# First version of a hand-synchronised kernel: conditioned adapter, top-2 expert routing, and a tiled expert and shared feed-forward with gather and scatter-add

A Trainium2 kernel in raw Bass, reviewed for correctness before it was run.

## The reference

~~~python
import numpy as np
import jax
import jax.numpy as jnp
def _softmax(x, axis=-1):
    return jax.nn.softmax(x, axis=axis)
def _gelu(x):
    return jax.nn.gelu(x, approximate=True)
def _silu(x):
    return jax.nn.silu(x)
def _sigmoid(x):
    return jax.nn.sigmoid(x)
def _layernorm(x, axis=-1, eps=1e-05):
    m = jnp.mean(x, axis=axis, keepdims=True)
    v = jnp.var(x, axis=axis, keepdims=True)
    return (x - m) / jnp.sqrt(v + eps)
def _scatter_add(tgt, idx, src, axis=0):
    return tgt.at[idx].add(src)
def _segment_sum(src, seg, n):
    return jax.ops.segment_sum(src, seg, n)
kernel_name = 'mk_adaln_ffn_d1_seqx_r8_0ed05b'
def setup_inputs(seed: int=0):
    np.random.seed(seed)
    _w = jnp.asarray
    def _rec_inputs():
        import jax
        import jax.numpy as jnp
        _rk = jax.random.key(seed)
        x = -0.000125 + 0.9999 * jax.random.normal(jax.random.fold_in(_rk, 1), (2, 512, 128), jnp.float32)
        _lenS = 512 - jax.random.randint(jax.random.fold_in(_rk, 7), (2,), 0, max(1, 512 // 4) + 1, jnp.int32)
        _lenS2 = 512 - jax.random.randint(jax.random.fold_in(_rk, 8), (2,), 0, max(1, 512 // 4) + 1, jnp.int32)
        cond_512 = 0.0061147 + 1.02565 * jax.random.normal(jax.random.fold_in(_rk, 11), (2, 64), jnp.float32)
        return (x, cond_512)
    x, cond_512 = _rec_inputs()
    def _L0_cond_setup():
        import jax, jax.numpy as jnp
        import numpy as np
        B, S, D, H, C = (8, 512, 128, 32, 64)
        INIT_RANGE = 0.01
        key = jax.random.key(seed)
        ks = jax.random.split(key, 6)
        return {'hidden_states': jax.random.normal(ks[0], (B, S, D), dtype=jnp.float32), 'conditions': jax.random.normal(ks[1], (B, C), dtype=jnp.float32), 'down_project': jax.random.normal(ks[2], (D, H), dtype=jnp.float32) * INIT_RANGE, 'down_gamma': jax.random.normal(ks[3], (C, H), dtype=jnp.float32), 'down_beta': jnp.zeros((C, H), dtype=jnp.float32), 'up_project': jax.random.normal(ks[4], (H, D), dtype=jnp.float32) * INIT_RANGE, 'up_gamma': jax.random.normal(ks[5], (C, D), dtype=jnp.float32), 'up_beta': jnp.zeros((C, D), dtype=jnp.float32)}
    _L0_cond_all = _L0_cond_setup()
    _L0_cond_in = {k: v for k, v in _L0_cond_all.items() if k in ('down_project', 'down_gamma', 'down_beta', 'up_project', 'up_gamma', 'up_beta')}
    del _L0_cond_all
    def _L0_ffn_setup():
        import jax, jax.numpy as jnp
        import numpy as np
        B, S, D, F, E, NS, K = (2, 128, 128, 512, 8, 8, 2)
        FS = F // NS
        key = jax.random.key(seed)
        ks = jax.random.split(key, 8)
        scale = 0.02
        return {'hidden_states': jax.random.normal(ks[0], (B, S, D), jnp.float32), 'gate_W': jax.random.normal(ks[1], (E, D), jnp.float32) * scale, 'w1_e': jax.random.normal(ks[2], (E, D, F), jnp.float32) * scale, 'w3_e': jax.random.normal(ks[3], (E, D, F), jnp.float32) * scale, 'w2_e': jax.random.normal(ks[4], (E, F, D), jnp.float32) * scale, 'w1_s': jax.random.normal(ks[5], (NS, D, FS), jnp.float32) * scale, 'w3_s': jax.random.normal(ks[6], (NS, D, FS), jnp.float32) * scale, 'w2_s': jax.random.normal(ks[7], (NS, FS, D), jnp.float32) * scale}
    _L0_ffn_all = _L0_ffn_setup()
    _L0_ffn_in = {k: v for k, v in _L0_ffn_all.items() if k in ('gate_W', 'w1_e', 'w3_e', 'w2_e', 'w1_s', 'w3_s', 'w2_s')}
    del _L0_ffn_all
    return {'x': x, 'cond_512': cond_512, 'L0_cond_down_project': _L0_cond_in['down_project'], 'L0_cond_down_gamma': _L0_cond_in['down_gamma'], 'L0_cond_down_beta': _L0_cond_in['down_beta'], 'L0_cond_up_project': _L0_cond_in['up_project'], 'L0_cond_up_gamma': _L0_cond_in['up_gamma'], 'L0_cond_up_beta': _L0_cond_in['up_beta'], 'L0_ffn_gate_W': _L0_ffn_in['gate_W'], 'L0_ffn_w1_e': _L0_ffn_in['w1_e'], 'L0_ffn_w3_e': _L0_ffn_in['w3_e'], 'L0_ffn_w2_e': _L0_ffn_in['w2_e'], 'L0_ffn_w1_s': _L0_ffn_in['w1_s'], 'L0_ffn_w3_s': _L0_ffn_in['w3_s'], 'L0_ffn_w2_s': _L0_ffn_in['w2_s']}
def reference(x, cond_512, L0_cond_down_project, L0_cond_down_gamma, L0_cond_down_beta, L0_cond_up_project, L0_cond_up_gamma, L0_cond_up_beta, L0_ffn_gate_W, L0_ffn_w1_e, L0_ffn_w3_e, L0_ffn_w2_e, L0_ffn_w1_s, L0_ffn_w3_s, L0_ffn_w2_s):
    import jax
    import jax.numpy as jnp
    def _L0_cond_ref(hidden_states, conditions, down_project, down_gamma, down_beta, up_project, up_gamma, up_beta):
        import jax, jax.numpy as jnp
        import numpy as np
        B, S, D, H, C = (8, 512, 128, 32, 64)
        INIT_RANGE = 0.01
        dg = conditions @ down_gamma
        db = conditions @ down_beta
        ug = conditions @ up_gamma
        ub = conditions @ up_beta
        w_down = down_project[None, :, :] * dg[:, None, :] + db[:, None, :]
        down = jnp.einsum('bsd,bdh->bsh', hidden_states, w_down)
        act = jax.nn.relu(down)
        w_up = up_project[None, :, :] * ug[:, None, :] + ub[:, None, :]
        up = jnp.einsum('bsh,bhd->bsd', act, w_up)
        return up + hidden_states
    def _L0_ffn_ref(hidden_states, gate_W, w1_e, w3_e, w2_e, w1_s, w3_s, w2_s):
        import jax, jax.numpy as jnp
        import numpy as np
        B, S, D, F, E, NS, K = (2, 128, 128, 512, 8, 8, 2)
        FS = F // NS
        b, s, d = hidden_states.shape
        e = gate_W.shape[0]
        flat = hidden_states.reshape(-1, d)
        T = flat.shape[0]
        logits = (flat @ gate_W.T).astype(jnp.float32)
        probs = jax.nn.softmax(logits, axis=-1)
        top_v, top_i = jax.lax.top_k(probs, K)
        gates = jnp.zeros((T, e), probs.dtype).at[jnp.arange(T)[:, None], top_i].set(top_v)
        g = jax.nn.silu(jnp.einsum('td,edf->etf', flat, w1_e))
        u = jnp.einsum('td,edf->etf', flat, w3_e)
        out_e = jnp.einsum('etf,efd->etd', g * u, w2_e)
        routed = jnp.einsum('te,etd->td', gates, out_e).reshape(b, s, d)
        gs = jax.nn.silu(jnp.einsum('bsd,ndf->nbsf', hidden_states, w1_s))
        us = jnp.einsum('bsd,ndf->nbsf', hidden_states, w3_s)
        shared = jnp.einsum('nbsf,nfd->bsd', gs * us, w2_s) / w1_s.shape[0]
        alpha = 0.5
        return alpha * shared + (1.0 - alpha) * routed
    x = x + _L0_ffn_ref(_L0_cond_ref(x, cond_512, L0_cond_down_project, L0_cond_down_gamma, L0_cond_down_beta, L0_cond_up_project, L0_cond_up_gamma, L0_cond_up_beta), L0_ffn_gate_W, L0_ffn_w1_e, L0_ffn_w3_e, L0_ffn_w2_e, L0_ffn_w1_s, L0_ffn_w3_s, L0_ffn_w2_s)
    return x
_drawn_inputs = setup_inputs
def setup_inputs(seed=0):
    import zlib
    import numpy as np
    out = dict(_drawn_inputs(seed))
    spreads = {'L0_cond_down_beta': (0.0, 0.1), 'L0_cond_up_beta': (0.0, 0.1)}
    factors = {}
    for name, (base, spread) in spreads.items():
        noise = np.random.default_rng([zlib.crc32(name.encode()), seed]).standard_normal(out[name].shape)
        drawn = base * np.exp(spread * noise) if base else spread * noise
        out[name] = jnp.asarray(drawn.astype(out[name].dtype))
    for name, factor in factors.items():
        out[name] = (out[name] * factor).astype(out[name].dtype)
    return out
~~~

## The kernel

A first version; none has passed the check yet.

The kernel computes the conditioned down/up adapter with a residual, routes each token to its top two of eight experts, and packs the routed tokens into 128-slot tiles by prefix sums and one-hot matmuls. The shared experts are folded into a ninth expert that covers eight further tiles. The 31 tiles run through a two-slot pipeline: indirect gather, transpose, gated layer 1, transpose, layer 2, indirect scatter-add into `out` or `sum_b`. Operands are split into high and low float32r parts to keep accuracy, and every engine is ordered by counted semaphores.

~~~python
from contextlib import ExitStack
import concourse.bass as bass
from concourse import mybir
F32 = mybir.dt.float32
F32R = mybir.dt.float32r
BF16 = mybir.dt.bfloat16
I32 = mybir.dt.int32
U32 = mybir.dt.uint32
ALU = mybir.AluOpType
ACT = mybir.ActivationFunctionType
AX = mybir.AxisListType.X
P = 128
TOPK = 2
def build(nc, x, x_cols, cond, mods, down_project, up_project, gate, w13, w2, out):
    B, S, D = x.shape
    C = cond.shape[0]
    H = down_project.shape[1]
    E = gate.shape[1]
    F = w13.shape[2] // 2
    T = B * S
    TT = T // P
    TB = S // P
    FC = F // P
    SHARED = E
    RT = TOPK * TT + E - 1
    NT = TT + RT
    RTP = RT + RT % 2
    ALPHA = 0.5
    GATE_SHARED = ALPHA / E
    M = mods.shape[1]
    assert D == P and F == 512 and NT == 31
    with ExitStack() as ctx:
        def sb(name, shape, dt=F32):
            return ctx.enter_context(nc.sbuf_tensor(name, shape, dt))
        def psum(name, shape, dt=F32):
            return ctx.enter_context(nc.psum_tensor(name, shape, dt))
        def sem(name):
            return ctx.enter_context(nc.semaphore(name))
        x2_rows = nc.dram_tensor("x2_rows", [T, D], F32, kind="Internal").ap()
        sum_b = nc.dram_tensor("sum_b", [T + P, D], F32, kind="Internal").ap()
        sums = [out, sum_b]
        raw = sb("raw", [P, 2, 3 * F])
        w13_hi = sb("w13_hi", [P, E + 1, 2 * F], F32R)
        w13_lo = sb("w13_lo", [P, E + 1, 2 * F], F32R)
        w2_parts = sb("w2_parts", [P, E + 1, FC, 2, D], F32R)
        xT = sb("xT", [P, T])
        x_tok = sb("x_tok", [P, TT, D])
        cond_sb = sb("cond_sb", [C, B])
        cond_wide = sb("cond_wide", [C, B, P])
        mods_sb = sb("mods_sb", [C, M])
        dp_sb = sb("dp_sb", [P, H])
        up_sb = sb("up_sb", [H, D])
        gate_sb = sb("gate_sb", [P, E])
        w_down = sb("w_down", [P, B, H])
        w_up = sb("w_up", [H, B, D])
        act_sb = sb("act_sb", [H, T])
        x2T = sb("x2T", [P, T])
        x2_tok = sb("x2_tok", [P, TT, D])
        ident = sb("ident", [P, P])
        zeros = sb("zeros", [P, (T + P) // P * D])
        desc = sb("desc", [P, E])
        thresholds = sb("thresholds", [P, TT])
        tile_iota = sb("tile_iota", [P, RTP])
        slot_iota = sb("slot_iota", [P, P])
        token_iota = sb("token_iota", [P, TT])
        dump_row = sb("dump_row", [P, 1])
        before = sb("before", [P, P], BF16)
        ones = sb("ones", [P, P], BF16)
        shifted = sb("shifted", [P, TT, E])
        exps = sb("exps", [P, TT, E])
        probs = sb("probs", [P, 2, TT, E])
        col = sb("col", [P, 6, TT])
        eq = sb("eq", [P, TT, E])
        cand = sb("cand", [P, TT, E])
        chosen = sb("chosen", [P, TOPK, TT, E])
        sel = sb("sel", [P, TT, E], BF16)
        pre = sb("pre", [P, 4, 4 + TT, E])
        filled = sb("filled", [P, E, TT])
        base = sb("base", [P, 4, 4 + E])
        rank = sb("rank", [P, TT, E])
        pos_all = sb("pos_all", [P, TOPK, TT, E])
        pos_f = sb("pos_f", [P, TOPK * TT])
        pos = sb("pos", [P, TOPK * TT], I32)
        in_tile = sb("in_tile", [P, TOPK * TT], I32)
        tile_at = sb("tile_at", [P, TOPK * TT], I32)
        hot_slot = sb("hot_slot", [P, TOPK * TT, P], F32R)
        hot_tile = sb("hot_tile", [P, TOPK * TT, RTP])
        payload = sb("payload", [P, TOPK * TT, 3], F32R)
        spread = sb("spread", [P, TOPK * TT, 3, RTP], F32R)
        slot_info = sb("slot_info", [P, 3, RTP])
        passed = sb("passed", [P, RTP, E])
        expert_of = sb("expert_of", [P, 2, RTP])
        empty = sb("empty", [P, RTP])
        src_f = sb("src_f", [P, RTP])
        dst_f = sb("dst_f", [P, RTP])
        src_idx = sb("src_idx", [P, TT + RTP], U32)
        dst_idx = sb("dst_idx", [P, TT + RTP], U32)
        slot_gate = sb("slot_gate", [P, TT + RTP])
        tile_expert = sb("tile_expert", [P, TT + RTP], I32)
        src_now = sb("src_now", [P, 2], U32)
        dst_now = sb("dst_now", [P, 2], U32)
        xg = sb("xg", [P, 2, D])
        xh = sb("xh", [P, 2, P], F32R)
        xl = sb("xl", [P, 2, P], F32R)
        silu = sb("silu", [P, 2, F])
        h = sb("h", [P, 2, F])
        hh = sb("hh", [P, 2, F], F32R)
        hl = sb("hl", [P, 2, F], F32R)
        y_main = sb("y_main", [P, 2, D])
        y = sb("y", [P, 2, D])
        gu = psum("gu", [P, 4, 512])
        hT = psum("hT", [P, 2, 512])
        px = psum("px", [P, 512])
        py = psum("py", [P, 512])
        loaded_small = sem("loaded_small")
        loaded_x = sem("loaded_x")
        loaded_rows = sem("loaded_rows")
        raw_loaded = [sem(f"raw_loaded{s}") for s in range(2)]
        consts = sem("consts")
        zeroed = sem("zeroed")
        sums_set = sem("sums_set")
        front = sem("front")
        front_pe = sem("front_pe")
        front_act = sem("front_act")
        prep_hi = sem("prep_hi")
        prep_lo = sem("prep_lo")
        x2_stored = sem("x2_stored")
        idx_copied = sem("idx_copied")
        gathered = [sem(f"gathered{s}") for s in range(2)]
        scattered = [sem(f"scattered{s}") for s in range(2)]
        xT_done = sem("xT_done")
        xh_done = sem("xh_done")
        xl_done = sem("xl_done")
        g_done = sem("g_done")
        u_done = sem("u_done")
        silu_done = sem("silu_done")
        h_done = sem("h_done")
        hT_done = sem("hT_done")
        hh_done = sem("hh_done")
        hl_done = sem("hl_done")
        y_done = sem("y_done")
        y_main_done = sem("y_main_done")
        y_out = sem("y_out")
        merged = sem("merged")
        front_all = sem("front_all")
        N_ZERO = 3
        FRONT_W = 4
        block = ctx.enter_context(nc.Block())
        def tile_loop(eng, first, last, step):
            n = (last - first + 1) // 2
            with eng.Fori(0, n) as i:
                for k in range(2):
                    step(2 * i + (first + k), i + (first + k) // 2, (first + k) % 2)
            if (last - first + 1) % 2:
                step(last, last // 2, last % 2)
        @block.sync
        def _(sp):
            sp.dma_start(cond_sb[:], cond).then_inc(loaded_small, 16)
            sp.dma_start(mods_sb[:], mods).then_inc(loaded_small, 16)
            sp.dma_start(dp_sb[:], down_project).then_inc(loaded_small, 16)
            sp.dma_start(up_sb[:], up_project).then_inc(loaded_small, 16)
            sp.dma_start(gate_sb[:], gate).then_inc(loaded_small, 16)
            sp.dma_start(xT[:], x_cols).then_inc(loaded_x, 16)
            sp.dma_start(x_tok[:], x.rearrange("b (j p) d -> p (b j) d", p=P)).then_inc(loaded_rows, 16)
            for n in range(E + 1):
                e = SHARED if n == 0 else n - 1
                if n >= 2:
                    sp.wait_ge(prep_lo, n - 1)
                sp.dma_start(raw[:, n % 2, 0:2 * F], w13[:, e]).then_inc(raw_loaded[n % 2], 16)
                sp.dma_start(raw[:, n % 2, 2 * F:3 * F], w2[:, e]).then_inc(raw_loaded[n % 2], 16)
                if n == 1:
                    sp.wait_ge(zeroed, 1)
                    sp.dma_start(out[0:T], x.rearrange("b s d -> (b s) d")).then_inc(sums_set, 16)
                    sp.dma_start(out[T:T + P], zeros[:, 0:D]).then_inc(sums_set, 16)
                    sp.dma_start(sum_b.rearrange("(p a) d -> p (a d)", p=P), zeros[:]).then_inc(sums_set, 16)
            sp.wait_ge(front, FRONT_W + 4)
            sp.dma_start(x2_rows.rearrange("(j p) d -> p j d", p=P), x2_tok[:]).then_inc(x2_stored, 16)
            sp.wait_ge(sums_set, 16 * 3)
            sp.wait_ge(x2_stored, 16)
        @block.gpsimd
        def _(pool):
            nc.gpsimd.memset(zeros[:], 0.0).then_inc(zeroed, 1)
            nc.gpsimd.memset(ident[:], 0.0).then_inc(consts, 1)
            nc.gpsimd.memset(before[:], 0.0).then_inc(consts, 1)
            nc.gpsimd.memset(ones[:], 1.0).then_inc(consts, 1)
            pool.wait_ge(consts, 3)
            nc.gpsimd.affine_select(out=ident[:], in_=ident[:], compare_op=ALU.not_equal, fill=1.0,
                                    base=0, pattern=[[-1, P]], channel_multiplier=1).then_inc(consts, 1)
            nc.gpsimd.affine_select(out=before[:], in_=before[:], compare_op=ALU.is_ge, fill=1.0,
                                    base=0, pattern=[[-1, P]], channel_multiplier=1).then_inc(consts, 1)
            for ap, pattern, start, per_partition in (
                (desc[:], [[-1, E]], E, 0),
                (thresholds[:], [[P, TT]], 0, 0),
                (tile_iota[:], [[1, RTP]], 0, 0),
                (slot_iota[:], [[1, P]], 0, 0),
                (token_iota[:], [[P, TT]], 1, 1),
                (dump_row[:], [[0, 1]], T + 1, 1),
                (src_idx[:, 0:TT], [[P, TT]], 0, 1),
                (dst_idx[:, 0:TT], [[P, TT]], 0, 1),
                (tile_expert[:, 0:TT], [[0, TT]], SHARED, 0),
            ):
                nc.gpsimd.iota(ap, pattern=pattern, base=start, channel_multiplier=per_partition,
                               allow_small_or_imprecise_dtypes=True).then_inc(consts, 1)
            nc.gpsimd.memset(slot_gate[:, 0:TT], GATE_SHARED).then_inc(consts, 1)
            def gather(t, half, s, count):
                nc.gpsimd.tensor_copy(src_now[:, s:s + 1], src_idx[:, bass.ds(t, 1)]).then_inc(idx_copied, 1)
                pool.wait_ge(idx_copied, count)
                nc.gpsimd.indirect_dma_start(
                    out=xg[:, s], out_offset=None, in_=x2_rows,
                    in_offset=bass.IndirectOffsetOnAxis(ap=src_now[:, s:s + 1], axis=0),
                ).then_inc(gathered[s], 16)
            def scatter(t, half, s, count, wait_previous=True):
                nc.gpsimd.tensor_copy(dst_now[:, s:s + 1], dst_idx[:, bass.ds(t, 1)]).then_inc(idx_copied, 1)
                pool.wait_ge(idx_copied, count)
                pool.wait_ge(y_out, t + 1)
                if wait_previous:
                    pool.wait_ge(scattered[s], 16 * half)
                nc.gpsimd.indirect_dma_start(
                    out=sums[s], out_offset=bass.IndirectOffsetOnAxis(ap=dst_now[:, s:s + 1], axis=0),
                    in_=y[:, s], in_offset=None, compute_op=ALU.add,
                ).then_inc(scattered[s], 16)
            pool.wait_ge(consts, 15)
            pool.wait_ge(x2_stored, 16)
            gather(0, 0, 0, 1)
            gather(1, 0, 1, 2)
            pool.wait_ge(sums_set, 16 * 3)
            pool.wait_ge(front_all, 1)
            for t in range(2):
                pool.wait_ge(xT_done, t + 1)
                gather(t + 2, 1, t, 2 * t + 3)
                scatter(t, 0, t, 2 * t + 4, wait_previous=False)
            def step(t, half, s):
                pool.wait_ge(xT_done, t + 1)
                gather(t + 2, half + 1, s, 2 * t + 3)
                scatter(t, half, s, 2 * t + 4)
            tile_loop(pool, 2, NT - 3, step)
            for t in (NT - 2, NT - 1):
                scatter(t, t // 2, t % 2, NT + t + 1)
            pool.wait_ge(scattered[0], 16 * ((NT + 1) // 2))
            pool.wait_ge(scattered[1], 16 * (NT // 2))
            pool.dma_start(out[0:T], sum_b[0:T], accum_op=ALU.add,
                           max_dma_last_dim=8192).then_inc(merged, 16)
            pool.wait_ge(merged, 16)
        @block.scalar
        def _(act):
            act.wait_ge(front_pe, 2)
            nc.scalar.activation(act_sb[:, 0:S], gu[0:H, 2], ACT.Relu).then_inc(front_act, 1)
            nc.scalar.activation(act_sb[:, S:T], gu[0:H, 3], ACT.Relu).then_inc(front_act, 1)
            act.wait_ge(front, FRONT_W + 6)
            nc.scalar.activation(exps[:], shifted[:], ACT.Exp).then_inc(front_act, 1)
            for n in range(E + 1):
                e = SHARED if n == 0 else n - 1
                act.wait_ge(raw_loaded[n % 2], 32 * (n // 2 + 1))
                nc.scalar.activation(w13_hi[:, e], raw[:, n % 2, 0:2 * F], ACT.Copy)
                nc.scalar.activation(w2_parts[:, e, :, 0], raw[:, n % 2, 2 * F:3 * F].rearrange(
                    "p (c d) -> p c d", c=FC), ACT.Copy).then_inc(prep_hi, 1)
            def split_x(t, s):
                act.wait_ge(xT_done, t + 1)
                nc.scalar.activation(xh[:, s], px[:, 0:P], ACT.Copy).then_inc(xh_done, 1)
            def silu_g(t, s):
                act.wait_ge(g_done, t + 1)
                nc.scalar.activation(silu[:, s], gu[:, s], ACT.Silu).then_inc(silu_done, 1)
            def split_h(t, s):
                act.wait_ge(hT_done, t + 1)
                nc.scalar.activation(hh[:, s], hT[:, s], ACT.Copy).then_inc(hh_done, 1)
            split_x(0, 0)
            silu_g(0, 0)
            split_x(1, 1)
            def step(t, half, s):
                silu_g(t, s)
                split_x(t + 1, 1 - s)
                split_h(t - 1, 1 - s)
            tile_loop(act, 1, NT - 2, step)
            silu_g(NT - 1, (NT - 1) % 2)
            split_h(NT - 2, (NT - 2) % 2)
            split_h(NT - 1, (NT - 1) % 2)
        @block.vector
        def _(dve):
            step_no = [0]
            def chain(ins, wait=True):
                step_no[0] += 1
                ins.then_inc(front, 1)
                if wait:
                    dve.wait_ge(front, step_no[0])
            tt, ts, stt = nc.vector.tensor_tensor, nc.vector.tensor_scalar, nc.vector.scalar_tensor_tensor
            dve.wait_ge(loaded_small, 16 * 5)
            nc.vector.tensor_copy(cond_wide[:], cond_sb[:].unsqueeze(2).to_broadcast([C, B, P])).then_inc(front, 1)
            step_no[0] = 1
            dve.wait_ge(front_pe, 1)
            chain(tt(w_down[:], gu[:, 0:2, 0:H], dp_sb[:].unsqueeze(1).to_broadcast([P, B, H]), ALU.mult))
            chain(tt(w_down[:], w_down[:], gu[:, 0:2, H:2 * H], ALU.add), wait=False)
            nc.vector.tensor_tensor(w_up[:], gu[0:H, 0:2, 2 * H:2 * H + D],
                                    up_sb[:].unsqueeze(1).to_broadcast([H, B, D]), ALU.mult).then_inc(zeroed, 1)
            dve.wait_ge(zeroed, 2)
            chain(tt(w_up[:], w_up[:], gu[0:H, 0:2, 2 * H + D:2 * H + 2 * D], ALU.add), wait=False)
            assert step_no[0] == FRONT_W
            dve.wait_ge(loaded_x, 16)
            dve.wait_ge(front_pe, 3)
            chain(tt(x2T[:, 0:S], hT[:, 0], xT[:, 0:S], ALU.add), wait=False)
            dve.wait_ge(front_pe, 4)
            chain(tt(x2T[:, S:T], hT[:, 1], xT[:, S:T], ALU.add), wait=False)
            dve.wait_ge(front_pe, 5)
            dve.wait_ge(loaded_rows, 16)
            for b in range(B):
                chain(tt(x2_tok[:, TB * b:TB * b + TB], gu[:, b].rearrange("p (j d) -> p j d", j=TB),
                         x_tok[:, TB * b:TB * b + TB], ALU.add), wait=False)
            def wide(a):
                return a.unsqueeze(2).to_broadcast([P, TT, E])
            logits = px[:, 0:TT * E].rearrange("p (j e) -> p j e", e=E)
            desc_w = desc[:].unsqueeze(1).to_broadcast([P, TT, E])
            dve.wait_ge(front_pe, 6)
            chain(nc.vector.tensor_reduce(col[:, 0], logits, AX, ALU.max))
            chain(tt(shifted[:], logits, wide(col[:, 0]), ALU.subtract))
            dve.wait_ge(front_act, 3)
            chain(nc.vector.tensor_reduce(col[:, 1], exps[:], AX, ALU.add))
            chain(nc.vector.reciprocal(col[:, 2], col[:, 1]))
            chain(tt(probs[:, 0], exps[:], wide(col[:, 2]), ALU.mult))
            dve.wait_ge(consts, 15)
            for k in range(TOPK):
                chain(nc.vector.tensor_reduce(col[:, 3 + k], probs[:, k], AX, ALU.max))
                chain(tt(eq[:], probs[:, k], wide(col[:, 3 + k]), ALU.is_equal))
                chain(tt(cand[:], eq[:], desc_w, ALU.mult))
                chain(nc.vector.tensor_reduce(col[:, 5], cand[:], AX, ALU.max))
                chain(tt(chosen[:, k], cand[:], wide(col[:, 5]), ALU.is_equal))
                if k == 0:
                    chain(stt(probs[:, 1], chosen[:, 0], -4.0, probs[:, 0], ALU.mult, ALU.add))
            chain(nc.vector.memset(pre[:], 0.0), wait=False)
            chain(nc.vector.memset(base[:], 0.0), wait=False)
            chain(tt(sel[:], chosen[:, 0], chosen[:, 1], ALU.add), wait=False)
            sel_step = step_no[0]
            assert sel_step == SEL_STEP, sel_step
            dve.wait_ge(front_pe, 7)
            counts = py[:, 0:2 * TT * E].rearrange("p (k j e) -> p k j e", k=2, e=E)
            chain(nc.vector.tensor_copy(pre[:, 0, 4:], counts[:, 1]))
            for n, sh in enumerate((1, 2, 4)):
                chain(tt(pre[:, n + 1, 4:], pre[:, n, 4:], pre[:, n, 4 - sh:4 - sh + TT], ALU.add))
            chain(tt(filled[:], pre[:, 3, 4 + TT - 1].unsqueeze(2).to_broadcast([P, E, TT]),
                     thresholds[:].unsqueeze(1).to_broadcast([P, E, TT]), ALU.is_gt))
            chain(nc.vector.tensor_reduce(base[:, 0, 4:], filled[:], AX, ALU.add))
            for n, sh in enumerate((1, 2, 4)):
                chain(tt(base[:, n + 1, 4:], base[:, n, 4:], base[:, n, 4 - sh:4 - sh + E], ALU.add))
            chain(tt(rank[:], counts[:, 0], pre[:, 3, 3:3 + TT], ALU.add))
            chain(stt(rank[:], base[:, 3, 3:3 + E].unsqueeze(1).to_broadcast([P, TT, E]), float(P), rank[:],
                      ALU.mult, ALU.add))
            for k in range(TOPK):
                chain(tt(pos_all[:, k], chosen[:, k], rank[:], ALU.mult))
            chain(nc.vector.tensor_reduce(pos_f[:], pos_all[:].rearrange("p k j e -> p (k j) e"), AX, ALU.add))
            chain(nc.vector.tensor_copy(pos[:], pos_f[:]))
            chain(ts(in_tile[:], pos[:], P - 1, None, ALU.bitwise_and), wait=False)
            chain(ts(tile_at[:], pos[:], P.bit_length() - 1, None, ALU.logical_shift_right))
            NP = TOPK * TT
            chain(tt(hot_tile[:], tile_at[:].unsqueeze(2).to_broadcast([P, NP, RTP]),
                     tile_iota[:].unsqueeze(1).to_broadcast([P, NP, RTP]), ALU.is_equal), wait=False)
            chain(ts(col[:, 3:5], col[:, 3:5], 1.0 - ALPHA, None, ALU.mult))
            for k in range(TOPK):
                chain(nc.vector.tensor_copy(payload[:, TT * k:TT * k + TT, 0], token_iota[:]), wait=False)
            gates2 = col[:, 3:5].rearrange("p k j -> p (k j)")
            chain(nc.vector.tensor_copy(payload[:, :, 1], gates2))
            chain(tt(payload[:, :, 2], gates2, payload[:, :, 1].bitcast(F32), ALU.subtract))
            chain(tt(spread[:], hot_tile[:].unsqueeze(2).to_broadcast([P, NP, 3, RTP]),
                     payload[:].bitcast(F32).unsqueeze(3).to_broadcast([P, NP, 3, RTP]), ALU.mult), wait=False)
            chain(tt(hot_slot[:], in_tile[:].unsqueeze(2).to_broadcast([P, NP, P]),
                     slot_iota[:].unsqueeze(1).to_broadcast([P, NP, P]), ALU.is_equal), wait=False)
            assert step_no[0] == HOT_STEP, step_no[0]
            chain(tt(passed[:], tile_iota[:].unsqueeze(2).to_broadcast([P, RTP, E]),
                     base[:, 3, 4:].unsqueeze(1).to_broadcast([P, RTP, E]), ALU.is_ge))
            chain(nc.vector.tensor_reduce(expert_of[:, 0], passed[:], AX, ALU.add))
            chain(ts(tile_expert[:, TT:], expert_of[:, 0], float(E - 1), None, ALU.min), wait=False)
            dve.wait_ge(front_pe, 8)
            chain(nc.vector.tensor_copy(slot_info[:], px[:, 0:3 * RTP].rearrange("p (c t) -> p c t", c=3)))
            chain(tt(slot_gate[:, TT:], slot_info[:, 1], slot_info[:, 2], ALU.add), wait=False)
            chain(ts(src_idx[:, TT:], slot_info[:, 0], -1.0, 0.0, ALU.add, ALU.max), wait=False)
            chain(ts(empty[:], slot_info[:, 0], 0.0, dump_row[:, 0:1], ALU.is_equal, ALU.mult))
            chain(stt(dst_idx[:, TT:], slot_info[:, 0], -1.0, empty[:], ALU.add, ALU.add), wait=False)
            nc.vector.memset(col[:, 0], 0.0).then_inc(front_all, 1)
            for n in range(E + 1):
                e = SHARED if n == 0 else n - 1
                dve.wait_ge(prep_hi, n + 1)
                tt(w13_lo[:, e], raw[:, n % 2, 0:2 * F], w13_hi[:, e].bitcast(F32), ALU.subtract)
                tt(w2_parts[:, e, :, 1], raw[:, n % 2, 2 * F:3 * F].rearrange("p (c d) -> p c d", c=FC),
                   w2_parts[:, e, :, 0].bitcast(F32), ALU.subtract).then_inc(prep_lo, 1)
            def split_x(t, s):
                dve.wait_ge(xh_done, t + 1)
                tt(xl[:, s], px[:, 0:P], xh[:, s].bitcast(F32), ALU.subtract).then_inc(xl_done, 1)
            def mix(t, s):
                dve.wait_ge(u_done, t + 1)
                dve.wait_ge(silu_done, t + 1)
                stt(h[:, s], silu[:, s], slot_gate[:, bass.ds(t, 1)], gu[:, 2 + s], ALU.mult,
                    ALU.mult).then_inc(h_done, 1)
            def split_h(t, s):
                dve.wait_ge(hh_done, t + 1)
                tt(hl[:, s], hT[:, s], hh[:, s].bitcast(F32), ALU.subtract).then_inc(hl_done, 1)
            def y_rows(t, half, s, first=False):
                dve.wait_ge(y_done, t + 1)
                if not first:
                    dve.wait_ge(scattered[s], 16 * half)
                nc.vector.tensor_copy(y_main[:, s], py[:, 0:D]).then_inc(y_main_done, 1)
                dve.wait_ge(y_main_done, t + 1)
                tt(y[:, s], y_main[:, s], py[:, D:2 * D], ALU.add).then_inc(y_out, 1)
            split_x(0, 0)
            mix(0, 0)
            split_x(1, 1)
            mix(1, 1)
            split_x(2, 0)
            split_h(0, 0)
            for t in (2, 3):
                mix(t, t % 2)
                split_x(t + 1, (t + 1) % 2)
                split_h(t - 1, (t - 1) % 2)
                y_rows(t - 2, 0, t % 2, first=True)
            def step(t, half, s):
                mix(t, s)
                split_x(t + 1, 1 - s)
                split_h(t - 1, 1 - s)
                y_rows(t - 2, half - 1, s)
            tile_loop(dve, 4, NT - 2, step)
            mix(NT - 1, (NT - 1) % 2)
            split_h(NT - 2, (NT - 2) % 2)
            y_rows(NT - 3, (NT - 3) // 2, (NT - 3) % 2)
            split_h(NT - 1, (NT - 1) % 2)
            y_rows(NT - 2, (NT - 2) // 2, (NT - 2) % 2)
            y_rows(NT - 1, (NT - 1) // 2, (NT - 1) % 2)
        @block.tensor
        def _(pe):
            mm = nc.tensor.matmul
            pe.wait_ge(front, 1)
            for b in range(B):
                i = mm(gu[:, b, 0:M], cond_wide[:, b], mods_sb[:], start=True, stop=True)
            i.then_inc(front_pe, 1)
            pe.wait_ge(loaded_x, 16)
            pe.wait_ge(front, 3)
            for b in range(B):
                i = mm(gu[0:H, 2 + b], w_down[:, b], xT[:, S * b:S * b + S], start=True, stop=True)
            i.then_inc(front_pe, 1)
            pe.wait_ge(front, FRONT_W)
            for b in range(B):
                pe.wait_ge(front_act, b + 1)
                mm(hT[:, b], w_up[:, b], act_sb[:, S * b:S * b + S], start=True, stop=True).then_inc(front_pe, 1)
            for j in range(TT):
                i = mm(gu[:, j // TB, D * (j % TB):D * (j % TB) + D], act_sb[:, P * j:P * j + P], w_up[:, j // TB],
                       start=True, stop=True)
            i.then_inc(front_pe, 1)
            pe.wait_ge(front, FRONT_W + 2)
            for j in range(TT):
                i = mm(px[:, E * j:E * j + E], x2T[:, P * j:P * j + P], gate_sb[:], start=True, stop=True)
            i.then_inc(front_pe, 1)
            pe.wait_ge(front, SEL_STEP)
            sel2 = sel[:].rearrange("p j e -> p (j e)")
            mm(py[:, 0:TT * E], before[:], sel2, start=True, stop=True)
            mm(py[:, TT * E:2 * TT * E], ones[:], sel2, start=True, stop=True).then_inc(front_pe, 1)
            pe.wait_ge(front, HOT_STEP)
            for n in range(TOPK * TT):
                i = mm(px[:, 0:3 * RTP], hot_slot[:, n], spread[:, n].rearrange("p c t -> p (c t)"),
                       start=(n == 0), stop=(n == TOPK * TT - 1))
            i.then_inc(front_pe, 1)
            def transpose_x(t, s, count):
                pe.wait_ge(gathered[s], count)
                nc.tensor.transpose(px[:, 0:P], xg[:, s], ident[:]).then_inc(xT_done, 1)
            def layer1(t, s):
                e = pe.value_load(tile_expert[0:1, bass.ds(t, 1)], min_val=0, max_val=E)
                pe.wait_ge(xl_done, t + 1)
                for part, done in ((0, g_done), (1, u_done)):
                    acc = gu[:, 2 * part + s]
                    cols = slice(part * F, part * F + F)
                    mm(acc, xh[:, s], w13_hi[:, bass.ds(e, 1), cols], start=True, stop=False)
                    mm(acc, xh[:, s], w13_lo[:, bass.ds(e, 1), cols], start=False, stop=False)
                    mm(acc, xl[:, s], w13_hi[:, bass.ds(e, 1), cols], start=False, stop=True).then_inc(done, 1)
            def transpose_h(t, s):
                pe.wait_ge(h_done, t + 1)
                for c in range(FC):
                    i = nc.tensor.transpose(hT[:, s, P * c:P * c + P], h[:, s, P * c:P * c + P], ident[:])
                i.then_inc(hT_done, 1)
            def layer2(t, s, first=False):
                e = pe.value_load(tile_expert[0:1, bass.ds(t, 1)], min_val=0, max_val=E)
                pe.wait_ge(hl_done, t + 1)
                if not first:
                    pe.wait_ge(y_out, t)
                for c in range(FC):
                    f = slice(P * c, P * c + P)
                    mm(py[:, 0:2 * D], hh[:, s, f],
                       w2_parts[:, bass.ds(e, 1), c].rearrange("p e k d -> p (e k d)"), start=(c == 0), stop=False)
                    i = mm(py[:, 0:D], hl[:, s, f],
                           w2_parts[:, bass.ds(e, 1), c, 0].rearrange("p e d -> p (e d)"), start=False, stop=(c == FC - 1))
                i.then_inc(y_done, 1)
            pe.wait_ge(front_all, 1)
            pe.wait_ge(prep_lo, E + 1)
            transpose_x(0, 0, 16)
            layer1(0, 0)
            transpose_x(1, 1, 16)
            layer1(1, 1)
            transpose_x(2, 0, 32)
            transpose_h(0, 0)
            layer1(2, 0)
            transpose_x(3, 1, 32)
            transpose_h(1, 1)
            layer2(0, 0, first=True)
            def step(t, half, s):
                layer1(t, s)
                transpose_x(t + 1, 1 - s, 16 * ((half + 1) if s == 0 else (half + 2)))
                transpose_h(t - 1, 1 - s)
                layer2(t - 2, s)
            tile_loop(pe, 3, NT - 2, step)
            layer1(NT - 1, (NT - 1) % 2)
            transpose_h(NT - 2, (NT - 2) % 2)
            layer2(NT - 3, (NT - 3) % 2)
            transpose_h(NT - 1, (NT - 1) % 2)
            layer2(NT - 2, (NT - 2) % 2)
            layer2(NT - 1, (NT - 1) % 2)
SEL_STEP = 27
HOT_STEP = 52
def kernel(**inputs):
    import numpy as np
    import concourse.bacc as bacc
    from concourse.bass_utils import run_bass_kernel_spmd
    given = {k: np.asarray(v) for k, v in inputs.items()}
    x = given["x"]
    B, S, D = x.shape
    E, _, F = given["L0_ffn_w1_e"].shape
    w1_s, w3_s, w2_s = (given["L0_ffn_" + n] for n in ("w1_s", "w3_s", "w2_s"))
    w1 = np.concatenate([given["L0_ffn_w1_e"].transpose(1, 0, 2), w1_s.transpose(1, 0, 2).reshape(D, 1, F)], axis=1)
    w3 = np.concatenate([given["L0_ffn_w3_e"].transpose(1, 0, 2), w3_s.transpose(1, 0, 2).reshape(D, 1, F)], axis=1)
    w2 = np.concatenate([given["L0_ffn_w2_e"], w2_s.reshape(1, F, D)], axis=0)
    laid = {
        "x": x,
        "x_cols": x.reshape(B * S, D).T,
        "cond": given["cond_512"].T,
        "mods": np.concatenate([given["L0_cond_" + n] for n in ("down_gamma", "down_beta", "up_gamma", "up_beta")], axis=1),
        "down_project": given["L0_cond_down_project"],
        "up_project": given["L0_cond_up_project"],
        "gate": given["L0_ffn_gate_W"].T,
        "w13": np.concatenate([w1, w3], axis=2),
        "w2": w2.reshape(E + 1, F // 128, 128, D).transpose(2, 0, 1, 3).reshape(128, E + 1, F // 128 * D),
    }
    nc = bacc.Bacc("TRN2", target_bir_lowering=False, num_devices=1)
    arrays, args = {}, []
    for name, a in laid.items():
        a = np.ascontiguousarray(a)
        arrays["in_" + name] = a
        args.append(nc.dram_tensor("in_" + name, a.shape, mybir.dt.from_np(a.dtype), kind="ExternalInput").ap())
    args.append(nc.dram_tensor("out_0", (B * S + 128, D), F32, kind="ExternalOutput").ap())
    build(nc, *args)
    result = run_bass_kernel_spmd(nc, [arrays], core_ids=[0]).results[0]["out_0"]
    return result[:B * S].reshape(B, S, D)
~~~

## The check

The check is the build for the chip, then a run in the instruction-level simulator with its race detector on. The run must end, and the outputs must be finite and agree with the reference within bounds. The ways it can end:

A. it passes
B. a data race: two accesses to the same memory (SBUF, PSUM or DRAM) that nothing orders, a PSUM bank conflict among them
C. a semaphore race: a wait that different increments can meet, or an increment or clear that is not ordered with a wait and can change what the wait sees
D. deadlock or hang: instructions wait on each other for ever, whether the build finds the cycle, the simulator stops, or the run times out
E. NaN or inf turns up in an output or on the way
F. wrong values: finite, but they differ from the reference by more than the check allows
G. a read of memory that was never written or still holds another tile's data, or an access out of bounds
H. the build refuses the kernel: no space, an operand or instruction that the hardware rules do not allow, or a check of the builder such as low-precision accumulation
I. the chip stops the program with an error

## The review, before the run

**Space and step counts: safe.** PSUM use is gu 4 + hT 2 + px 1 + py 1 = 8 banks. SBUF is roughly 195 KB per partition, under the ≈208 KiB that the Trainium skill ("SBUF — State Buffer") calls usable. The DVE chain reaches 4 at `FRONT_W`, 27 at `SEL_STEP` and 52 at `HOT_STEP`. `consts` reaches 3+2+9+1 = 15.

**Routing: safe.** `before` is 1 where p<q, so ranks are exclusive. The `pre` and `base` pads are zeroed. Ties take the lowest expert through `desc`. Empty slots go to distinct dump rows T+p, so the indices within one scatter are unique.

**Tile buffers: mostly safe.**
- px passes from ACT to DVE through `xh_done`, and back to PE through `xl_done`.
- gu, hT, silu, h, hh and hl are each re-entered only after a wait that implies the old reader finished.
- `gathered`, `scattered` and `idx_copied` totals match (16 and 15 scatters; last index count 62).
- `dst_now[:, s]` is rewritten before `pool.wait_ge(scattered[s], 16 * half)`. That is doubtful if the DMA reads its indices late.

**Semaphore `zeroed`: not safe.** It has two unrelated producers.
- Pool increments it after `memset(zeros[:], 0.0)`.
- DVE increments it after the `w_up` multiply: `.then_inc(zeroed, 1)`, then `dve.wait_ge(zeroed, 2)`.
- SP runs `sp.wait_ge(zeroed, 1)` and then copies `zeros` into `out[T:T+P]` and `sum_b`.

Either increment can satisfy SP's threshold of 1. Before its increment DVE has waited only on `loaded_small`, `front` and `front_pe`. None of these depends on Pool or on SP having passed its wait. If DVE came first, SP would read `zeros` before the memset. The usual timing favours Pool, but nothing enforces it. DVE's own wait for 2 is sound because it needs both increments. Some other waits on several increments, such as `loaded_small` at 80 and `sums_set` at 48, ask for the full total.

**Pool order against the pipeline: a cycle.** Pool issues `gather(t + 2)` and then `scatter(t)`, which blocks on `pool.wait_ge(y_out, t + 1)`.
- At t=0, Pool stops in scatter(0) until `y_out` is 1, so gather(3) has not been issued.
- PE runs `transpose_x(3, 1, 32)`, which needs gather(3), before `layer2(0, 0, first=True)`.
- DVE runs `split_x(3)` before `y_rows(0)`, and `split_x(3)` needs that same transpose.
- `y_out` 1 therefore needs gather(3), which needs scatter(0), which needs `y_out` 1.

The same shape recurs in steady state. PE's `transpose_x(t+1)` precedes `layer2(t-2)`, while gather(t+1) follows scatter(t-2). Scattering t-1 after gather(t+2) would break the cycle. As shown, the run cannot end.

**Which fault comes first.** The `zeroed` conflict arises in the opening loads and adapter work. The stall is reached only after routing and all nine weight splits. A race detector that checks increments against earlier waits stops at `zeroed`. One that accepts the observed Pool-first order runs on into the hang.

**Other risks.** Layer 1 passes a `[P, 1, 512]` moving operand against a `[P, 512]` output, which a builder might refuse. py columns D:2D never see `stop=True`, but that code lies beyond the stall. Split-precision numerics look adequate.

The place that deserves the least trust is the shared `zeroed` semaphore, followed closely by Pool's gather/scatter order.

Chances: A 1%, B 6%, C 46%, D 38%, E 1%, F 1%, G 1%, H 5%, I 1%.

Forecast: C

## The result

The version failed with a semaphore race.

~~~text
SemaphoreRace: DVE (I-348) increments semaphore 106:zeroed from 1 to 2 and is not ordered after SP (I-64)'s wait for it >= 1, which can be met by Pool (I-94) (incremented it to 1) and also by this update: on hardware the wait may pass after either.
~~~

## The repair

A later version passed the same check. Against the failing version:

~~~diff
--- before.py
+++ after.py
@@ -97,8 +97,6 @@
         dst_idx = sb("dst_idx", [P, TT + RTP], U32)
         slot_gate = sb("slot_gate", [P, TT + RTP])
         tile_expert = sb("tile_expert", [P, TT + RTP], I32)
-        src_now = sb("src_now", [P, 2], U32)
-        dst_now = sb("dst_now", [P, 2], U32)
         xg = sb("xg", [P, 2, D])
         xh = sb("xh", [P, 2, P], F32R)
         xl = sb("xl", [P, 2, P], F32R)
@@ -118,6 +116,7 @@
         raw_loaded = [sem(f"raw_loaded{s}") for s in range(2)]
         consts = sem("consts")
         zeroed = sem("zeroed")
+        up_scaled = sem("up_scaled")
         sums_set = sem("sums_set")
         front = sem("front")
         front_pe = sem("front_pe")
@@ -125,7 +124,6 @@
         prep_hi = sem("prep_hi")
         prep_lo = sem("prep_lo")
         x2_stored = sem("x2_stored")
-        idx_copied = sem("idx_copied")
         gathered = [sem(f"gathered{s}") for s in range(2)]
         scattered = [sem(f"scattered{s}") for s in range(2)]
         xT_done = sem("xT_done")
@@ -202,40 +200,32 @@
                 nc.gpsimd.iota(ap, pattern=pattern, base=start, channel_multiplier=per_partition,
                                allow_small_or_imprecise_dtypes=True).then_inc(consts, 1)
             nc.gpsimd.memset(slot_gate[:, 0:TT], GATE_SHARED).then_inc(consts, 1)
-            def gather(t, half, s, count):
-                nc.gpsimd.tensor_copy(src_now[:, s:s + 1], src_idx[:, bass.ds(t, 1)]).then_inc(idx_copied, 1)
-                pool.wait_ge(idx_copied, count)
+            def gather(t):
+                if t >= 2:
+                    pool.wait_ge(xT_done, t - 1)
                 nc.gpsimd.indirect_dma_start(
-                    out=xg[:, s], out_offset=None, in_=x2_rows,
-                    in_offset=bass.IndirectOffsetOnAxis(ap=src_now[:, s:s + 1], axis=0),
-                ).then_inc(gathered[s], 16)
-            def scatter(t, half, s, count, wait_previous=True):
-                nc.gpsimd.tensor_copy(dst_now[:, s:s + 1], dst_idx[:, bass.ds(t, 1)]).then_inc(idx_copied, 1)
-                pool.wait_ge(idx_copied, count)
+                    out=xg[:, t % 2], out_offset=None, in_=x2_rows,
+                    in_offset=bass.IndirectOffsetOnAxis(ap=src_idx[:, t:t + 1], axis=0),
+                ).then_inc(gathered[t % 2], 16)
+            def scatter_add(t):
                 pool.wait_ge(y_out, t + 1)
-                if wait_previous:
-                    pool.wait_ge(scattered[s], 16 * half)
+                if t >= 2:
+                    pool.wait_ge(scattered[t % 2], 16 * (t // 2))
                 nc.gpsimd.indirect_dma_start(
-                    out=sums[s], out_offset=bass.IndirectOffsetOnAxis(ap=dst_now[:, s:s + 1], axis=0),
-                    in_=y[:, s], in_offset=None, compute_op=ALU.add,
-                ).then_inc(scattered[s], 16)
+                    out=sums[t % 2], out_offset=bass.IndirectOffsetOnAxis(ap=dst_idx[:, t:t + 1], axis=0),
+                    in_=y[:, t % 2], in_offset=None, compute_op=ALU.add,
+                ).then_inc(scattered[t % 2], 16)
             pool.wait_ge(consts, 15)
             pool.wait_ge(x2_stored, 16)
-            gather(0, 0, 0, 1)
-            gather(1, 0, 1, 2)
+            gather(0)
+            gather(1)
             pool.wait_ge(sums_set, 16 * 3)
             pool.wait_ge(front_all, 1)
-            for t in range(2):
-                pool.wait_ge(xT_done, t + 1)
-                gather(t + 2, 1, t, 2 * t + 3)
-                scatter(t, 0, t, 2 * t + 4, wait_previous=False)
-            def step(t, half, s):
-                pool.wait_ge(xT_done, t + 1)
-                gather(t + 2, half + 1, s, 2 * t + 3)
-                scatter(t, half, s, 2 * t + 4)
-            tile_loop(pool, 2, NT - 3, step)
-            for t in (NT - 2, NT - 1):
-                scatter(t, t // 2, t % 2, NT + t + 1)
+            gather(2)
+            for t in range(NT):
+                if t + 3 < NT:
+                    gather(t + 3)
+                scatter_add(t)
             pool.wait_ge(scattered[0], 16 * ((NT + 1) // 2))
             pool.wait_ge(scattered[1], 16 * (NT // 2))
             pool.dma_start(out[0:T], sum_b[0:T], accum_op=ALU.add,
@@ -290,8 +280,8 @@
             chain(tt(w_down[:], gu[:, 0:2, 0:H], dp_sb[:].unsqueeze(1).to_broadcast([P, B, H]), ALU.mult))
             chain(tt(w_down[:], w_down[:], gu[:, 0:2, H:2 * H], ALU.add), wait=False)
             nc.vector.tensor_tensor(w_up[:], gu[0:H, 0:2, 2 * H:2 * H + D],
-                                    up_sb[:].unsqueeze(1).to_broadcast([H, B, D]), ALU.mult).then_inc(zeroed, 1)
-            dve.wait_ge(zeroed, 2)
+                                    up_sb[:].unsqueeze(1).to_broadcast([H, B, D]), ALU.mult).then_inc(up_scaled, 1)
+            dve.wait_ge(up_scaled, 1)
             chain(tt(w_up[:], w_up[:], gu[0:H, 0:2, 2 * H + D:2 * H + 2 * D], ALU.add), wait=False)
             assert step_no[0] == FRONT_W
             dve.wait_ge(loaded_x, 16)
~~~

## Which parts matter

Each of these was run through the same check:

- only the part of the repair at lines 121 to 121 (from `sums_set = sem("sums_set")`) of the failing version: failed with a semaphore race, as before
- only the part of the repair at lines 205 to 238 (from `def gather(t, half, s, count):`) of the failing version: failed with a semaphore race, as before
- the repair without its part at lines 100 to 101 (from `src_now = sb("src_now", [P, 2], U32)`) of the failing version: passed the check
- the repair without its part at lines 128 to 128 (from `idx_copied = sem("idx_copied")`) of the failing version: passed the check
- the repair without its part at lines 293 to 294 (from `up_sb[:].unsqueeze(1).to_broadcast([H, B, D]), ALU.mult).then_inc(zero`) of the failing version: failed with a semaphore race, as before

## Why

**The fault.** The semaphore `zeroed` has two producers that mean different things. Pool raises it when the zero buffer is written: `nc.gpsimd.memset(zeros[:], 0.0).then_inc(zeroed, 1)`. DVE raises the same semaphore after the `w_up` multiply: `up_sb[:].unsqueeze(1).to_broadcast([H, B, D]), ALU.mult).then_inc(zeroed, 1)`.

There are also two waiters. DVE waits with `dve.wait_ge(zeroed, 2)`. That wait is sound, because 2 is the total and both increments are needed. SP waits with `sp.wait_ge(zeroed, 1)` and then copies `zeros` into `out[T:T + P]` and into `sum_b`. Either increment alone reaches 1.

**Why nothing orders them.** Before its increment, DVE waits for `loaded_small` at 80, for `front_pe` at 1 and for `front` at 2.

- The five small loads stand in SP's code before the `zeroed` wait, so their completion does not show that SP has passed it.
- The `front_pe` increment comes from matmuls that wait for `front` at 1, which DVE itself raises.
- No link in this chain passes through Pool's memset or through SP's wait.

In the simulated run Pool came first and took the semaphore to 1. DVE then took it from 1 to 2. The detector found that SP's wait for 1 could have been met by that second update too, and it names exactly these three parties.

**What removes it.** The repair declares `up_scaled` and moves DVE's increment and wait to it: `.then_inc(up_scaled, 1)` and `dve.wait_ge(up_scaled, 1)`. `zeroed` and `up_scaled` then have one producer each. SP's threshold of 1 can only mean that the memset has finished. This cures the fault and does not merely silence the check, because the wrong increment can no longer release the copy.

The runs agree. The repair without the DVE lines fails as before. Declaring `up_scaled` alone changes nothing, since nothing uses it yet. The declaration is needed only so that the DVE lines have a name to use. Those two parts by themselves were not run.

**What has nothing to do with this message.** The rewritten gather and scatter code, tried alone, fails with the same race. Keeping the unused `src_now`/`dst_now` or `idx_copied` declarations still passes, so deleting them is tidying.

**What stays open.** The code of the failing version also contains a wait cycle.

- On Pool, in trip t=0 of `for t in range(2)`, gather(2) is followed by scatter(0), which waits for `y_out` at 1. Gather(3) comes only in trip t=1.
- On PE, `transpose_x(3, 1, 32)` stands before `layer2(0, 0, first=True)` and waits for `gathered[1]` at 32, which needs gather(3).
- On DVE, `y_rows` for tile 0, which raises `y_out` to 1, waits for `y_done` at 1, which that layer 2 raises.

So Pool waits for DVE, DVE waits for PE, and PE waits for a gather that Pool has not yet issued. The repair issues `gather(t + 3)` before `scatter_add(t)`, which opens the cycle. The repair without this part was not run, so the stall follows from the code and no run shows it. The other changes in that part, such as the direct use of `src_idx` and `dst_idx` columns in place of copies, were not tested by themselves either.

## On a chip

It could do harm: if DVE's increment arrived before Pool's memset had finished, SP could copy unwritten `zeros` into `sum_b`, which the code later adds into `out`. In this version the wait cycle described above stands before that add, so wrong values would reach `out` by this path only once the cycle is opened. The code makes that order unlikely, since the memset is Pool's first instruction while DVE waits for five loads and two matmuls, but nothing enforces it. This rests on the code and on the Trainium skill ("Trainium Architecture — The Big Picture"), which says that engines run in parallel and synchronise only through semaphores.

## The review in hindsight

The review named the cause and chose the right letter. The deciding step was to list both producers of `zeroed` and set each against SP's threshold: "Either increment can satisfy SP's threshold of 1." It then followed DVE's earlier waits and found that none depends on Pool or on SP having passed its wait. It also separated the sound wait, DVE's for the full total of 2, from the unsound one.

It found a second candidate, the cycle in Pool's gather and scatter order, and asked which would be reached first. It placed `zeroed` in the opening loads and the stall after routing, which fits the report. Its remark that scattering t-1 after gather(t+2) would break the cycle is the order that the repair uses.

The two worries under "Other risks", the `[P, 1, 512]` moving operand and the py columns without `stop=True`, were not real for this check. Those lines are unchanged in the version that passed.

## What to carry to other kernels

For every semaphore, list all the instructions that increment it, and test each wait against each producer. A wait below the total of several unordered producers can be released by the wrong one, even when the simulated order is the intended one. Give each event its own semaphore, or wait for the full total after checking that no producer depends on that wait. When a hand-synchronised kernel shows two faults, the first report says nothing about the second, so follow the waits past it as well.
